# A change to a kernel

A Trainium2 kernel in raw Bass. Each change is traced through the code before it is run; then its result is given, and at the end why.

## The reference

~~~python
import numpy as np
import jax
import jax.numpy as jnp
def _softmax(x, axis=-1):
    return jax.nn.softmax(x, axis=axis)
def _gelu(x):
    return jax.nn.gelu(x, approximate=True)
def _silu(x):
    return jax.nn.silu(x)
def _sigmoid(x):
    return jax.nn.sigmoid(x)
def _layernorm(x, axis=-1, eps=1e-5):
    m = jnp.mean(x, axis=axis, keepdims=True)
    v = jnp.var(x, axis=axis, keepdims=True)
    return (x - m) / jnp.sqrt(v + eps)
def _scatter_add(tgt, idx, src, axis=0):
    return tgt.at[idx].add(src)
def _segment_sum(src, seg, n):
    return jax.ops.segment_sum(src, seg, n)
kernel_name = 'mk_adj_preln_d1_adj_256_915fe2'
def setup_inputs(seed: int = 0):
    np.random.seed(seed)
    _w = jnp.asarray
    def _rec_inputs():
        import jax
        import jax.numpy as jnp
        _gk = jax.random.key(seed)
        x = -0.0005207 + 1.001 * jax.random.normal(jax.random.fold_in(_gk, 1), (8192, 256), jnp.float32)
        _w = (1.0 + jnp.arange(8192, dtype=jnp.float32)) ** -0.5
        _w = _w / _w.mean()
        _pij = jnp.clip(0.00195312 * _w[:, None] * _w[None, :], 0.0, 1.0)
        _a = jax.random.uniform(jax.random.fold_in(_gk, 2), (8192, 8192)) < _pij
        adj = _a.astype(jnp.int32)
        return x, adj
    x, adj = _rec_inputs()
    def _L0_gnn_setup():
        import jax, jax.numpy as jnp
        import numpy as np
        N, D = (8192, 256)
        NEG_BIG = -9000000000000000.0
        key = jax.random.key(seed)
        k1, k2, k3 = jax.random.split(key, 3)
        h = jax.random.normal(k1, (N, D), dtype=jnp.float32)
        adj = jax.random.randint(k2, (N, N), 0, 2, dtype=jnp.int32)
        bound = np.sqrt(6.0 / (2 * D + 1)).astype(np.float32)
        a = jax.random.uniform(k3, (2 * D, 1), dtype=jnp.float32, minval=-bound, maxval=bound)
        return {'h': h, 'adj': adj, 'a': a}
    _L0_gnn_all = _L0_gnn_setup()
    _L0_gnn_in = {k: v for k, v in _L0_gnn_all.items() if k in ('a', )}
    del _L0_gnn_all
    return {
        "x": x,
        "adj": adj,
        "L0_gnn_a": _L0_gnn_in["a"],
    }
def reference(x, adj, L0_gnn_a):
    import jax
    import jax.numpy as jnp
    def _L0_gnn_ref(h, adj, a):
        import jax, jax.numpy as jnp
        import numpy as np
        N, D = (8192, 256)
        NEG_BIG = -9000000000000000.0
        d = h.shape[1]
        h1 = h @ a[:d]
        h2 = h @ a[d:]
        e = jax.nn.leaky_relu(h1 + h2.T, negative_slope=0.01)
        attention = jnp.where(adj > 0, e, NEG_BIG)
        attention = jax.nn.softmax(attention, axis=1)
        return attention @ h
    h = jnp.maximum(_layernorm(x, axis=-1), 0.0)
    x = x + _L0_gnn_ref(h, adj, L0_gnn_a)
    return x
_drawn_inputs = setup_inputs
def setup_inputs(seed=0):
    import zlib
    import numpy as np
    out = dict(_drawn_inputs(seed))
    spreads = {}
    factors = {}
    for name, (base, spread) in spreads.items():
        noise = np.random.default_rng([zlib.crc32(name.encode()), seed]).standard_normal(out[name].shape)
        drawn = base * np.exp(spread * noise) if base else spread * noise
        out[name] = jnp.asarray(drawn.astype(out[name].dtype))
    for name, factor in factors.items():
        out[name] = (out[name] * factor).astype(out[name].dtype)
    return out
~~~

## The kernel

This version passes the check below. Parts that the changes do not touch are left out, as marked.

~~~python
import concourse.bass as bass
from concourse import mybir
from contextlib import ExitStack
from collections import namedtuple
Visit = namedtuple("Visit", "v n0 b c0 its prev pb f pa make phase made nxt head tail")
def masked_graph_attention(nc, x, adj, a, out):
    f32, f32r, i32, i8 = mybir.dt.float32, mybir.dt.float32r, mybir.dt.int32, mybir.dt.int8
    f8 = mybir.dt.float8e5
    ALU = mybir.AluOpType
    ACT = mybir.ActivationFunctionType
    ds = bass.ds
    P = 128
    N, D = x.shape
    G = 4
    BLK = P * G
    NB = N // BLK
    NT = N // P
    CI, PI = 2, 4
    NTOT = NB * NB // CI
    PAIR = 2 * BLK
    WC = D + 2
    HL, LL = 4, 2
    TAIL = 6
    EPS = 1e-5
    SLOPE = 0.01
    HEADROOM = 35.0
    Q = NB // 4
    SH = NB // 2
    NPART = 3 * SH
    NFIN = 2 * SH
    WIDE = NB // CI
    x_w = x.rearrange("(c p e) d -> c p e d", p=P, e=G)
# ... lines 33 to 36 left out
    part = nc.dram_tensor("part_sums", (SH, P, G, WC), f32, kind="Internal").ap()
    r_dram = nc.dram_tensor("r_rows", (NB, BLK), f32, kind="Internal").ap()
    r_cols = r_dram.rearrange("c (p e) -> c p e", e=G)
    ctx = ExitStack()
    with ctx:
        def sb(name, shape, dt):
            return ctx.enter_context(nc.sbuf_tensor(name, shape, dt))
        def pb(name, shape, dt):
            return ctx.enter_context(nc.psum_tensor(name, shape, dt))
        def sem(name):
            return ctx.enter_context(nc.semaphore(name))
        h_hi = sb("h_hi", [P, NT, WC], f32r)
        h_lo = sb("h_lo", [P, NT, D], f32r)
# ... lines 50 to 54 left out
        W = sb("W", [P, 2, PAIR], f32)
        w_hi = sb("w_hi", [P, HL, PAIR], f32r)
        w_lo = sb("w_lo", [P, LL, PAIR], f32r)
        r_rep = sb("r_rep", [P, 2, BLK], f32)
        ident = sb("ident", [P, P], f32)
        ones = sb("ones", [P, P], f32)
        xb = sb("xb", [P, G, D], f32)
        xo = sb("xo", [P, G, WC], f32)
        hq = sb("hq", [P, G, D], f32)
        hb = sb("hb", [P, G, D], f32)
        stage = sb("stage", [P, G, WC], f32)
        hsum = sb("hsum", [P, D], f32)
        hmean, hshare = hb[:, 0, :], hb[:, 1, :]
        x_bufs = [xb[:, :, :], xo[:, :, 0:D]]
        h_bufs = [hb[:, :, :], stage[:, :, 0:D]]
        prior = xo[:, :, :]
        r_all = sb("r_all", [P, NT], f32)
        g_all = sb("g_all", [P, NT], f32)
        q4 = sb("q4", [P, CI, G], f32)
        bst = sb("bst", [P, CI, G, 6], f32)
        mv = sb("mv", [P, CI, G, 2], f32)
# ... lines 76 to 81 left out
        anorm = sb("anorm", [P, 2], f32)
        nshift = sb("nshift", [P, 2], f32)
        nn = sb("nn", [P, 1], f32)
        dsum = sb("dsum", [P, G], f32)
        eps = sb("eps", [P, G], f32)
        half = sb("half", [P, 2], f32)
# ... lines 88 to 91 left out
        T = pb("T", [P, CI, BLK], f32)
        T8 = T[:, :, :].rearrange("p c w -> p (c w)").bitcast(i8).rearrange("p (c i e) -> p c e i", c=CI, e=G)
        a_ps = pb("a_ps", [P, 2 * D], f32)
        hs_ps = pb("hs_ps", [P, 512], f32)
        hs_acc = hs_ps[:, 0:D]
        r_first = acc[:, G - 1, :]
        s_a = sem("a_loaded")
        s_aps = sem("a_in_psum")
        s_adj = [sem(f"adj_loaded{i}") for i in range(CI)]
        s_x = [sem("x_even_loaded"), sem("x_odd_loaded")]
        s_xres = sem("x_rows_of_block_loaded")
        s_xlast = sem("x_of_last_block_loaded")
        s_tail = sem("last_block_step")
        s_rd = sem("r_stored")
        s_rr = sem("r_rep_loaded")
        s_r0 = sem("r_rep_first_ready")
        s_lay = sem("r_first_laid_out")
        s_const = sem("constants_ready")
        s_pool = sem("pool_step")
# ... lines 111 to 114 left out
        s_hq = sem("h_scaled")
# ... lines 116 to 135 left out
        s_z = sem("normed_tiles")
        s_dot = sem("row_sums_done")
        s_ex = sem("exps_ready")
        s_hsum = sem("h_summed_by_tensor")
        s_hs = sem("h_summed_by_pool")
        s_hm = sem("h_total_ready")
        s_hh = sem("h_hi_ready")
        s_hl = sem("h_lo_ready")
        s_ns = sem("nshift_ready")
        s_mean = sem("h_mean_ready")
        block = ctx.enter_context(nc.Block())
        def run(eng, steps, h_made=None, h_summed=None):
            def visit(V):
                if V.its == 2:
                    steps(V, V.n0, V.c0, True, False, False)
                    steps(V, V.n0 + 1, V.c0 + CI, False, True, True)
                else:
# ... lines 153 to 156 left out
                    steps(V, V.n0 + V.its - 1, V.c0 + (V.its - 1) * CI, False, False, True)
            def quarter(v, q, prev, make=None, phase=None, made=None, nxt=None, head=False, turn=False):
                visit(Visit(v=v, n0=2 * v, b=v - SH * q, c0=Q * q, its=Q // CI, prev=prev,
                            pb=SH - 1 if turn else v - 1 - SH * q, f=None,
                            pa=v - SH - 1, make=make, phase=phase, made=made,
                            nxt=v + 1 - SH * q if nxt is None else nxt,
                            head=head, tail=False))
            def finals(m, prev):
                n0 = 2 * NPART + (2 + WIDE) * m
                visit(Visit(v=NPART + 2 * m, n0=n0, b=m, c0=NB - Q, its=Q // CI, prev=prev, pb=m + SH - 1, f=2 * m - 1,
                            pa=2 * SH - 1, make=None, phase=None, made=None, nxt=m + SH,
                            head=False, tail=False))
                tail = isinstance(m, int) and m == SH - 1
                visit(Visit(v=NPART + 2 * m + 1, n0=n0 + 2, b=m + SH, c0=0, its=WIDE, prev="rest", pb=m, f=2 * m,
                            pa=2 * SH + m, make=None, phase=None, made=None, nxt=None if tail else m + 1,
                            head=False, tail=tail))
            def two(j, q1, q2, prev1, prev2, nxt=None):
                quarter(5 + 2 * j, q1, prev1, make=SH + j, phase="early", made=SH - 1 + j, nxt=nxt)
                quarter(6 + 2 * j, q2, prev2, make=SH + j, phase="late", turn=q2 != q1)
# ... lines 176 to 198 left out
        def _(sp):
            def load_x(c, parity, wait):
                if wait:
                    sp.wait_ge(s_z, G * (c - 1))
                sp.dma_start(x_bufs[parity], x_w[c]).then_inc(s_x[parity], 16)
            def load_more_x(c):
                sp.wait_ge(s_z, G * c)
                if isinstance(c, int) and c == Q:
                    sp.wait_ge(s_dot, 2 * G * Q + 2)
                sp.sem_inc(s_lgate, 1)
                sp.dma_start(x_bufs[0], x_w[c]).then_inc(s_x[0], 16)
            def load_adj(b, c, n, kc, wait):
                if wait:
                    sp.wait_ge(s_mask, n * CI + kc - 1)
                    sp.sem_inc(s_lgate, 1)
                sp.dma_start(adj_in[:, kc, :, :], adj_v[b, :, :, ds(c * BLK, BLK)]).then_inc(s_adj[kc], 16)
            def load_r(V):
                if V.head:
                    sp.wait_ge(s_aps, 1)
                    sp.wait_ge(s_dot, 2 * G * (Q - 1) + 2)
                    sp.wait_ge(s_rd, 16 * 2)
                else:
                    sp.wait_ge(s_rd, 16 * (V.nxt + 1))
                    sp.sem_inc(s_lgate, 1)
                    sp.wait_ge(s_w, PI * V.n0)
                    sp.sem_inc(s_lgate, 1)
                    sp.wait_ge(s_rr, 16 * V.v)
                sp.sem_inc(s_lgate, 1)
                sp.dma_start(r_rep[:, (V.v + 1) % 2, :], r_dram[ds(V.nxt, 1), :].partition_broadcast(P)).then_inc(
                    s_rr, 16)
            def steps(V, n, c, first, second, last):
                if V.head and first:
                    load_x(0, 0, False)
                    sp.dma_start(r_rep[:, 1, :], a_row.partition_broadcast(P)).then_inc(s_a, 16)
                    load_x(1, 1, False)
                for kc in range(CI):
                    if V.head and not first:
                        load_x(c + kc, kc, True)
                    load_adj(V.b, c + kc, n, kc, not (V.head and first))
                    if V.phase in ("early", "whole") and first and kc == 0:
                        load_more_x(V.make)
                    if V.nxt is not None and last and kc == (1 if V.head else 0):
                        load_r(V)
            run(sp, steps)
            sp.wait_ge(s_mask, NTOT * CI - 1)
            sp.dma_start(x_last, x_t[NB - 1]).then_inc(s_xlast, 16)
            for t in range(G):
                sp.wait_ge(s_tail, TAIL * (t + 1))
                sp.dma_start(out_t[NB - 1][:, t, :], x_last[:, t, :]).then_inc(s_out, 16)
            sp.wait_ge(s_out, 16 * (NFIN - 1 + G))
        @block.gpsimd
        def _(pool):
            nc.gpsimd.memset(ident[:], 0.0).then_inc(s_pool, 1)
            nc.gpsimd.memset(ones[:], 1.0)
            nc.gpsimd.memset(mhalf[:], -0.5)
            nc.gpsimd.memset(half[:], 0.5)
            nc.gpsimd.memset(eps[:], EPS)
            nc.gpsimd.memset(zeros[:], 0.0)
            nc.gpsimd.memset(hsum[:], 0.0).then_inc(s_hs, 1)
            pool.wait_ge(s_pool, 1)
            nc.gpsimd.affine_select(out=ident[:], in_=ident[:], compare_op=ALU.not_equal, fill=1.0, base=0,
                                    pattern=[[-1, P]], channel_multiplier=1).then_inc(s_const, 1)
            pool.wait_ge(s_const, 1)
            pool.wait_ge(s_dot, 2)
            nc.gpsimd.tensor_tensor(nshift[:], anorm[:], half[:], ALU.pow).then_inc(s_pool, 1)
            pool.wait_ge(s_pool, 2)
            nc.gpsimd.tensor_scalar(anorm[:], nshift[:], -float(D) ** 0.5, HEADROOM,
                                    ALU.mult, ALU.add).then_inc(s_pool, 1)
            pool.wait_ge(s_pool, 3)
            nc.gpsimd.tensor_scalar(nn[:], anorm[:, 0:1], anorm[:, 1:2], 0.0, ALU.min, ALU.min).then_inc(s_ns, 1)
            def norm(c, parity):
                pool.wait_ge(s_st, c + 1)
                if not isinstance(c, int) or c > 1:
                    pool.wait_ge(s_z, G * (c - 1) if isinstance(c, int) and c < Q else G * c)
                nc.gpsimd.tensor_tensor(rstd[:, parity, :], mv[:, parity, :, 1], eps[:], ALU.add).then_inc(s_pool, 1)
                if not isinstance(c, int) or c > 0:
                    pool.wait_ge(s_rs, c)
                nc.gpsimd.tensor_tensor(nmean[:], zeros[:], mv[:, parity, :, 0], ALU.subtract)
                pool.wait_ge(s_pool, 2 * c + 4)
                nc.gpsimd.tensor_tensor(rstd[:, parity, :], rstd[:, parity, :], mhalf[:], ALU.pow).then_inc(s_pool, 1)
                pool.wait_ge(s_pool, 2 * c + 5)
                nc.gpsimd.tensor_tensor(shift[:, parity, :], nmean[:], rstd[:, parity, :], ALU.mult).then_inc(s_rs, 1)
            def scale_h(c, parity):
                h = h_bufs[parity]
                pool.wait_ge(s_z, G * (c + 1))
                pool.wait_ge(s_ex, c + 1)
                if not isinstance(c, int) or c > 0:
                    pool.wait_ge(s_hl, c)
                pool.sem_inc(s_pgate, 1)
                for e in range(G):
                    last = nc.gpsimd.tensor_scalar(hq[:, e, :], h[:, e, :], q4[:, parity, e:e + 1], 1.0,
                                                   ALU.mult, ALU.mult)
                last.then_inc(s_hq, 1)
            def sum_rows(c):
                for e in range(G):
                    pool.wait_ge(s_hs, G * (c - Q) + e + 1)
                    nc.gpsimd.tensor_tensor(hsum[:], hsum[:], hb[:, e, :], ALU.add).then_inc(s_hs, 1)
            def rest_h(c, parity):
                pool.wait_ge(s_hh, c + 1)
                pool.wait_ge(s_hq, c + 1)
                tiles = ds(G * c, G)
                for e in range(G):
                    tile = ds(G * c + e, 1)
                    nc.gpsimd.tensor_tensor(h_lo[:, tile, 0:D], hq[:, e:e + 1, :], h_hi[:, tile, 0:D].bitcast(f32),
                                            ALU.subtract)
                nc.gpsimd.tensor_tensor(h_hi[:, tiles, D + 1:WC],
                                        q4[:, parity, :].rearrange("p (e o) -> p e o", o=1),
                                        h_hi[:, tiles, D:D + 1].bitcast(f32), ALU.subtract).then_inc(s_hl, 1)
            def add_prior(V):
                pool.wait_ge(s_prior, 16 * (V.pa + 1))
                pool.wait_ge(s_free, G * V.v)
                for t in range(G):
                    last = nc.gpsimd.tensor_tensor(stage[:, t, :], stage[:, t, :], prior[:, t, :], ALU.add)
                last.then_inc(s_add, 1)
            def finish(f, t):
                i = G * f + t
                if t == 0:
                    pool.wait_ge(s_xres, 16 * (f + 1))
                pool.wait_ge(s_y, i + 1)
                nc.gpsimd.tensor_tensor(xb[:, t, :], xb[:, t, :], stage[:, t, 0:D], ALU.add).then_inc(s_fin, 1)
                pool.wait_ge(s_fin, i + 1)
                nc.gpsimd.tensor_tensor(xb[:, t, :], xb[:, t, :], hshare, ALU.add).then_inc(s_o, 1)
            def steps(V, n, c, first, second, last):
                if V.head and first:
                    norm(0, 0)
                    norm(1, 1)
                    scale_h(0, 0)
                    rest_h(0, 0)
                if V.head:
                    for kc in range(CI):
                        if c + kc + 2 < Q:
                            norm(c + kc + 2, kc)
                        if c + kc + 1 < Q:
                            scale_h(c + kc + 1, (kc + 1) % CI)
                            rest_h(c + kc + 1, (kc + 1) % CI)
                if V.made is not None and first:
                    scale_h(V.made, 0)
                    sum_rows(V.made)
                if V.prev in ("added", "rest") and first:
                    add_prior(V)
                if V.phase in ("early", "whole") and first:
                    norm(V.make, 0)
                if V.made is not None and first:
                    rest_h(V.made, 0)
                if V.prev in ("full", "rest") and second:
                    for t in range(G):
                        finish(V.f, t)
            run(pool, steps)
        @block.scalar
        def _(act):
            def h_rows(c, parity, tiles):
                h = h_bufs[parity]
                xs = x_bufs[parity]
                if 0 in tiles:
                    act.wait_ge(s_rs, c + 1)
                    if isinstance(c, int) and c < Q:
                        if c > 1:
                            act.wait_ge(s_hl, c - 1)
                            act.wait_ge(s_hsum, c - 1)
                    else:
                        act.wait_ge(s_hq, c)
                        act.wait_ge(s_hh, c)
                        if isinstance(c, int) and c == Q:
                            act.wait_ge(s_hsum, Q)
                        else:
                            act.wait_ge(s_hs, G * (c - Q) + 1)
                for e in tiles:
                    nc.scalar.activation(h[:, e, :], xs[:, e, :], ACT.Relu, bias=shift[:, parity, e:e + 1],
                                         scale=rstd[:, parity, e:e + 1]).then_inc(s_z, 1)
            def exps(c, parity):
                k = ds(G * c, G)
                act.wait_ge(s_dot, 2 * G * (c + 1) + 2)
                if isinstance(c, int) and c < Q:
                    if c == 0:
                        act.wait_ge(s_ns, 1)
                    if c > 1:
                        act.wait_ge(s_hl, c - 1)
                else:
                    act.wait_ge(s_hl, c)
                nc.scalar.activation(r_all[:, k], h12[:, parity, 0, :], ACT.Exp, bias=nn[:], scale=1.0 - SLOPE)
                nc.scalar.activation(g_all[:, k], h12[:, parity, 1, :], ACT.Exp, bias=nn[:], scale=SLOPE - 1.0)
                nc.scalar.activation(q4[:, parity, :], h12[:, parity, 1, :], ACT.Exp, bias=nn[:]).then_inc(s_ex, 1)
            def store_r(c):
                act.wait_ge(s_ex, c + 1)
                if not isinstance(c, int) or c > 0:
                    act.wait_ge(s_rd, 16 * c)
                act.dma_start(r_cols[c], r_all[:, ds(G * c, G)]).then_inc(s_rd, 16)
            def round_h(c, parity, tiles):
                h = h_bufs[parity]
                if 0 in tiles:
                    act.wait_ge(s_z, G * (c + 1))
                    act.wait_ge(s_ex, c + 1)
                for e in tiles:
                    nc.scalar.activation(h_hi[:, ds(G * c + e, 1), 0:D], h[:, e:e + 1, :], ACT.Copy,
                                         scale=q4[:, parity, e:e + 1])
                if G - 1 in tiles:
                    nc.scalar.activation(h_hi[:, ds(G * c, G), D:D + 1],
                                         q4[:, parity, :].rearrange("p (e o) -> p e o", o=1), ACT.Copy).then_inc(s_hh, 1)
            def convert(n, kc, wait):
                act.wait_ge(s_adj[kc], 16 * (n + 1))
                if wait:
                    act.wait_ge(s_T, n * CI + kc - 1)
                act.sem_inc(s_gate, 1)
                nc.scalar.activation(mask8[:, kc, :, :].rearrange("p t j -> p (t j)"),
                                     adj_in[:, kc, :, :].rearrange("p t j -> p (t j)"),
                                     ACT.Sign, bias=mhalf[:, 0:1], scale=1.0, saturate=False).then_inc(s_mask, 1)
            def round_w(g, k, wait):
                act.wait_ge(s_w, g + 1)
                if wait:
                    act.wait_ge(s_used, g + 1 - HL)
                nc.scalar.activation(w_hi[:, k % HL, :], W[:, k % 2, :], ACT.Relu).then_inc(s_hi, 1)
            def evacuate(V):
                if V.prev in ("first", "added"):
                    if isinstance(V.v, int) and V.v == 1:
                        act.wait_ge(s_hl, Q)
                        act.wait_ge(s_hsum, Q)
                    else:
# ... lines 416 to 420 left out
                for t in range(G):
                    if t < G - 1:
                        act.wait_ge(s_acc, (G - 1) * (V.v - 1) + t + 1)
                    else:
                        act.wait_ge(s_used, PI * V.n0)
                    nc.scalar.activation(stage[:, t, :], acc[:, t, 0:WC], ACT.Copy).then_inc(s_free, 1)
            def store_part(V):
                if V.prev == "first":
                    act.wait_ge(s_free, G * V.v)
                    act.dma_start(part[V.pb], stage[:, :, :]).then_inc(s_part, 16)
                else:
                    act.wait_ge(s_add, V.pa + 1)
                    act.dma_start(part[V.pb], stage[:, :, :]).then_inc(s_part, 16)
            def load_prior(V):
                if isinstance(V.pa, int) and V.pa == 0:
                    act.wait_ge(s_z, G * Q)
                else:
                    act.wait_ge(s_add, V.pa)
                act.wait_ge(s_part, 16 * (V.pa + 1))
                act.dma_start(prior, part[V.pb]).then_inc(s_prior, 16)
            def load_x_again(V):
                if isinstance(V.f, int) and V.f == 0:
                    act.wait_ge(s_z, G * NB)
                else:
                    act.wait_ge(s_out, 16 * V.f)
                act.dma_start(xb[:, :, :], x_t[V.pb]).then_inc(s_xres, 16)
            def normalise(f, t):
                i = G * f + t
                if t == 0:
                    act.wait_ge(s_rinv, f + 1)
                if not isinstance(f, int) or i > 0:
                    act.wait_ge(s_o, i)
                nc.scalar.activation(stage[:, t, 0:D], stage[:, t, 0:D], ACT.Copy, scale=rinv[:, t:t + 1])
                nc.scalar.activation(hshare, hmean, ACT.Copy, scale=zrow[:, t:t + 1]).then_inc(s_y, 1)
            def store_out(V):
                act.wait_ge(s_o, G * (V.f + 1))
                act.dma_start(out_t[V.pb], xb[:, :, :]).then_inc(s_out, 16)
            def start_step(V, c, k):
                kc = k // 2
                if k % 2 == 0 and c + 2 < Q:
                    h_rows(c + 2, kc, range(G))
                if k % 2 == 1 and c + 1 < Q:
                    exps(c + 1, (kc + 1) % CI)
                    round_h(c + 1, (kc + 1) % CI, range(G))
                    store_r(c + 1)
            def side_work(V, k):
                if V.made is not None:
                    if k == 0:
                        round_h(V.made, 0, [0, 1])
                    if k == 2:
                        round_h(V.made, 0, [2, 3])
                        store_r(V.made)
                if V.prev is not None:
                    if k == 1:
                        evacuate(V)
                if V.phase == "whole":
                    if k == 3:
                        h_rows(V.make, 0, [0, 1])
                    if k == 4:
                        h_rows(V.make, 0, [2, 3])
                if V.phase == "early":
                    if k == 6:
                        h_rows(V.make, 0, [0, 1])
                    if k == 7:
                        h_rows(V.make, 0, [2, 3])
                if V.phase in ("whole", "late") and k == 7:
                    exps(V.make, 0)
                if V.prev in ("first", "added") and k == 4:
                    store_part(V)
                if V.prev in ("added", "rest") and k == 0:
                    load_prior(V)
                if V.prev in ("full", "rest"):
                    if k == 2:
                        load_x_again(V)
                    if 3 <= k < 3 + G:
                        normalise(V.f, k - 3)
                    if k == 7:
                        store_out(V)
            def steps(V, n, c, first, second, last):
                if V.head and first:
                    act.wait_ge(s_a, 16)
                    nc.scalar.activation(a_ps[:, :], r_rep[:, 1, :], ACT.Copy).then_inc(s_aps, 1)
                    act.wait_ge(s_const, 1)
                    h_rows(0, 0, range(G))
                    convert(0, 0, False)
                    h_rows(1, 1, range(G))
                    exps(0, 0)
                    act.wait_ge(s_lay, 1)
                    nc.scalar.activation(r_rep[:, 0, :], r_first, ACT.Copy).then_inc(s_r0, 1)
                    round_h(0, 0, range(G))
                    store_r(0)
                for k in range(PI):
                    kc = k // 2
                    if V.head:
                        round_w(n * PI + k, k, not first)
                    if k % 2 == 0 and not (V.tail and last and kc == 1):
                        convert(n + (kc + 1) // CI, (kc + 1) % CI, not (V.head and first and kc == 0))
                    if not V.head:
                        round_w(n * PI + k, k, True)
                    if V.head:
                        start_step(V, c + kc, k)
                    if first:
                        side_work(V, k)
                    if second:
                        side_work(V, PI + k)
            def mean():
                act.wait_ge(s_hm, 1)
                act.wait_ge(s_hl, NB)
                nc.scalar.activation(hmean, hs_acc, ACT.Copy, scale=1.0 / N).then_inc(s_mean, 1)
            run(act, steps, h_summed=mean)
        @block.vector
        def _(dve):
            def stats(c, parity, loaded, tiles):
                xs = x_bufs[parity]
                if 0 in tiles:
                    dve.wait_ge(s_x[parity], 16 * loaded)
                    if not isinstance(c, int) or c > 1:
                        dve.wait_ge(s_rs, c - 1 if isinstance(c, int) and c < Q else c)
                for e in tiles:
                    last = nc.vector.bn_stats(bst[:, parity, e, :], xs[:, e, :])
                if G - 1 in tiles:
                    last.then_inc(s_bn, 1)
                    dve.wait_ge(s_bn, c + 1)
                    dve.sem_inc(s_vgate, 1)
                    for e in range(G):
                        last = nc.vector.bn_aggr(mv[:, parity, e, :], bst[:, parity, e, :])
                    last.then_inc(s_st, 1)
            def scores(c, parity, tiles):
                h = h_bufs[parity]
                early = isinstance(c, int) and c < Q
                out = [xo[:, 0, 0:D], xo[:, 1, 0:D]]
                if early:
                    out = [xb[:, 0, :], xb[:, 1, :]] if c == Q - 1 else [r_rep[:, 1, 0:D], r_rep[:, 1, D:2 * D]]
                if 0 in tiles:
                    if early:
                        if c > 1:
                            dve.wait_ge(s_ex, c - 1)
                    else:
                        dve.wait_ge(s_ex, c)
                for e in tiles:
                    dve.wait_ge(s_z, G * c + e + 1)
                    for j in range(2):
                        dve.wait_ge(s_dot, 2 * G * c + 2 * e + j + 1)
                        nc.vector.scalar_tensor_tensor(out[j], h[:, e, :], 1.0, a_ps[:, j * D:(j + 1) * D],
                                                       ALU.mult, ALU.mult, accum_out=h12[:, parity, j, e:e + 1]
                                                       ).then_inc(s_dot, 1)
            def weights(V, c, c_tot, g, k, wait):
                dve.wait_ge(s_T, c_tot + 1)
                if wait:
                    dve.wait_ge(s_lo, g - 1)
                for u in range(2):
                    e = 2 * (k % 2) + u
                    last = nc.vector.scalar_tensor_tensor(W[:, k % 2, u * BLK:(u + 1) * BLK], r_rep[:, V.v % 2, :],
                                                          g_all[:, ds(G * c + e, 1)], T8[:, k // 2, e, :],
                                                          ALU.max, ALU.mult)
                last.then_inc(s_w, 1)
            def subtract(g, k, wait):
                dve.wait_ge(s_hi, g + 1)
                if wait:
                    dve.wait_ge(s_used, g + 1 - LL)
                nc.vector.scalar_tensor_tensor(w_lo[:, k % LL, :], W[:, k % 2, :], 0.0, w_hi[:, k % HL, :].bitcast(f32),
                                               ALU.max, ALU.subtract).then_inc(s_lo, 1)
            def denominators(V):
                if V.prev == "rest":
# ... lines 585 to 588 left out
                if not isinstance(f, int) or f > 0:
                    dve.wait_ge(s_y, G * f)
                nc.vector.tensor_tensor(dsum[:], stage[:, :, D], stage[:, :, D + 1], ALU.add).then_inc(s_den, 1)
                dve.wait_ge(s_den, 3 * f + 1)
                nc.vector.tensor_scalar(zrow[:], dsum[:], 0.0, None, ALU.is_equal).then_inc(s_den, 1)
                dve.wait_ge(s_den, 3 * f + 2)
                nc.vector.tensor_tensor(den[:], zrow[:], dsum[:], ALU.add).then_inc(s_den, 1)
                dve.wait_ge(s_den, 3 * f + 3)
                nc.vector.reciprocal(rinv[:], den[:]).then_inc(s_rinv, 1)
            dve.wait_ge(s_a, 16)
            for j in range(2):
                nc.vector.scalar_tensor_tensor(stage[:, j, 0:D], r_rep[:, 1, j * D:(j + 1) * D], 1.0,
                                               r_rep[:, 1, j * D:(j + 1) * D], ALU.mult, ALU.mult,
                                               accum_out=anorm[:, j:j + 1]).then_inc(s_dot, 1)
            stats(0, 0, 1, range(G))
            stats(1, 1, 1, range(G))
            dve.wait_ge(s_aps, 1)
            scores(0, 0, range(G))
            dve.wait_ge(s_r0, 1)
            def side_work(V, k):
                if V.phase == "whole":
                    if k == 1:
                        stats(V.make, 0, V.make - 1, [0, 1])
                    if k == 2:
                        stats(V.make, 0, V.make - 1, [2, 3])
                    if k >= 4:
                        scores(V.make, 0, [k - 4])
                if V.phase == "early" and 1 <= k <= 4:
                    stats(V.make, 0, V.make - 1, [k - 1])
                if V.phase == "late" and k >= 4:
                    if k == 4 and V.prev == "added":
                        dve.wait_ge(s_add, V.pa + 1)
                    scores(V.make, 0, [k - 4])
                if V.prev in ("full", "rest") and k == 3:
                    denominators(V)
            def steps(V, n, c, first, second, last):
                if first and not V.head:
                    dve.wait_ge(s_rr, 16 * V.v)
                for k in range(PI):
                    kc = k // 2
                    g = n * PI + k
                    if V.head:
                        m = c + kc
                        dve.wait_ge(s_ex, m + 1)
                        weights(V, m, n * CI + kc, g, k, not (first and k < 2))
                        if k % 2 == 0 and m + 2 < Q:
                            stats(m + 2, kc, m // 2 + 2, range(G))
                        if m + 1 < Q:
                            scores(m + 1, (kc + 1) % CI, [0, 1] if k % 2 == 0 else [2, 3])
                        subtract(g, k, not (first and k < LL))
                    else:
                        if not (isinstance(V.v, int) and V.v == 1 and first and k < 2):
                            subtract(g - 2, (k + 2) % 4, True)
                        if first:
                            side_work(V, k)
                        if second:
                            side_work(V, PI + k)
                        weights(V, c + kc, n * CI + kc, g, k, True)
# ... lines 647 to 652 left out
            for t in range(G):
                if t < G - 1:
                    dve.wait_ge(s_acc, (G - 1) * (NPART + NFIN - 1) + t + 1)
                else:
                    dve.wait_ge(s_used, NTOT * PI)
                col = slice(t, t + 1)
                nc.vector.tensor_scalar(dsum[:, col], acc[:, t, D:D + 1], acc[:, t, D + 1:WC], None,
                                        ALU.add).then_inc(s_tail, 1)
                dve.wait_ge(s_tail, TAIL * t + 1)
                nc.vector.tensor_scalar(zrow[:, col], dsum[:, col], 0.0, None, ALU.is_equal).then_inc(s_tail, 1)
                dve.wait_ge(s_tail, TAIL * t + 2)
                nc.vector.tensor_tensor(den[:, col], zrow[:, col], dsum[:, col], ALU.add).then_inc(s_tail, 1)
                nc.vector.scalar_tensor_tensor(x_last[:, t, :], hmean, zrow[:, col], x_last[:, t, :],
                                               ALU.mult, ALU.add).then_inc(s_tail, 1)
# ... lines 667 to 672 left out
        def _(pe):
            pe.wait_ge(s_const, 1)
            def transpose_mask(n, kc, wait):
                g = n * CI + kc
                pe.wait_ge(s_mask, g + 1)
                if wait:
                    pe.wait_ge(s_w, 2 * (g - 1))
                for t in range(G):
                    last = nc.tensor.transpose(T[:, kc, t * P:(t + 1) * P], mask_words[:, kc, t, :], ident[:])
                last.then_inc(s_T, 1)
            def lay_out_first_r():
                pe.wait_ge(s_ex, 1)
                cells = r_first.rearrange("p (q e) -> p e q", e=G)
                for e in range(G):
                    last = nc.tensor.transpose(cells[:, e, :], r_all[:, e:e + 1].to_broadcast([P, P]), ident[:])
                last.then_inc(s_lay, 1)
            def sum_h(c, parity):
                h = h_bufs[parity]
                pe.wait_ge(s_z, G * (c + 1))
                for e in range(G):
                    last = nc.tensor.matmul(hs_acc, ones[:], h[:, e, :], start=c == 0 and e == 0,
                                            stop=False, skip_group_check=True)
                last.then_inc(s_hsum, 1)
            def add_row_sums():
                pe.wait_ge(s_hs, G * (NB - Q) + 1)
                nc.tensor.matmul(hs_acc, ones[:], hsum[:], start=False, stop=True,
                                 skip_group_check=True).then_inc(s_hm, 1)
            def products(V, c, g, k, start, stop):
                pe.wait_ge(s_hi, g + 1)
                pe.wait_ge(s_lo, g + 1)
                for t in range(G):
                    if start and not V.head:
                        pe.wait_ge(s_free, G * (V.v - 1) + t + 1)
                    for u in range(2):
                        tile = G * c + 2 * (k % 2) + u
                        cols = slice(u * BLK + t * P, u * BLK + (t + 1) * P)
                        rhs_hi = h_hi[:, ds(tile, 1), :].rearrange("p o w -> p (o w)")
                        rhs_lo = h_lo[:, ds(tile, 1), :].rearrange("p o w -> p (o w)")
                        nc.tensor.matmul(acc[:, t, 0:WC], w_hi[:, k % HL, cols], rhs_hi,
                                         start=start and u == 0, stop=False)
                        nc.tensor.matmul(acc[:, t, 0:D], w_hi[:, k % HL, cols], rhs_lo, start=False, stop=False)
                        last = nc.tensor.matmul(acc[:, t, 0:WC], w_lo[:, k % LL, cols], rhs_hi,
                                                start=False, stop=stop and u == 1)
                    if stop and t < G - 1:
                        last.then_inc(s_acc, 1)
                last.then_inc(s_used, 1)
            def steps(V, n, c, first, second, last):
                if V.head and first:
                    transpose_mask(0, 0, False)
                    lay_out_first_r()
                    sum_h(0, 0)
                    transpose_mask(0, 1, False)
                    sum_h(1, 1)
                if first and not V.head and V.its == 2:
                    pe.wait_ge(s_hl, V.c0 + Q)
                for k in range(PI):
                    kc = k // 2
                    if V.head:
                        pe.wait_ge(s_hl, c + kc + 1)
                    products(V, c + kc, n * PI + k, k, first and k == 0, last and k == PI - 1)
                    if k % 2 == 0 and not (V.tail and last):
                        transpose_mask(n + 1, kc, True)
                    if V.head and k % 2 == 1 and c + kc + 2 < Q:
                        sum_h(c + kc + 2, kc)
            run(pe, steps, h_made=add_row_sums)
_INS = ['x', 'adj', 'L0_gnn_a']
def kernel(**inputs):
    import numpy as _np
    import concourse.bacc as _bacc
    from concourse import mybir as _mybir
    from concourse.bass_utils import run_bass_kernel_spmd as _run
    nc = _bacc.Bacc("TRN2", target_bir_lowering=False, num_devices=1)
    arrays, args = {}, []
    for name in _INS:
        v = _np.ascontiguousarray(inputs[name])
        arrays[f"in_{name}_dram"] = v
        args.append(nc.dram_tensor(f"in_{name}_dram", v.shape, _mybir.dt.from_np(v.dtype), kind="ExternalInput").ap())
    shape = inputs["x"].shape
    args.append(nc.dram_tensor("out_dram", shape, _mybir.dt.from_np(_np.dtype("float32")), kind="ExternalOutput").ap())
    masked_graph_attention(nc, *args)
    r = _run(nc, [arrays], core_ids=[0])
    return r.results[0]["out_dram"]
~~~

## The check

Each version is built for the chip and then run in the instruction-level simulator with its race detector on. The run must end, and the outputs must be finite and agree with the reference within bounds. A version can fail by a data race, a semaphore race, a deadlock, NaN or inf, wrong values, a read of memory that it has not written, or a refusal by the build. The simulator fills memory that was never written with NaN and refuses most reads of bytes that still belong to an earlier tile.

## Change 1, to the kernel above

~~~diff
--- before.py
+++ after.py
@@ -66,6 +66,7 @@
         hsum = sb("hsum", [P, D], f32)
         hmean, hshare = hb[:, 0, :], hb[:, 1, :]
         x_bufs = [xb[:, :, :], xo[:, :, 0:D]]
+        x_ahead = W[:, 1, :].rearrange("p (e d) -> p e d", e=G)
         h_bufs = [hb[:, :, :], stage[:, :, 0:D]]
         prior = xo[:, :, :]
         r_all = sb("r_all", [P, NT], f32)
@@ -99,6 +100,7 @@
         s_aps = sem("a_in_psum")
         s_adj = [sem(f"adj_loaded{i}") for i in range(CI)]
         s_x = [sem("x_even_loaded"), sem("x_odd_loaded")]
+        s_xa = sem("x_ahead_loaded")
         s_xres = sem("x_rows_of_block_loaded")
         s_xlast = sem("x_of_last_block_loaded")
         s_tail = sem("last_block_step")
@@ -141,6 +143,8 @@
         s_hm = sem("h_total_ready")
         s_hh = sem("h_hi_ready")
         s_hl = sem("h_lo_ready")
+        s_h0 = sem("first_h_hi_tiles")
+        s_l0 = sem("first_h_lo_tiles")
         s_ns = sem("nshift_ready")
         s_mean = sem("h_mean_ready")
         block = ctx.enter_context(nc.Block())
@@ -234,6 +238,8 @@
                 for kc in range(CI):
                     if V.head and not first:
                         load_x(c + kc, kc, True)
+                    if V.head and first and kc == 1:
+                        sp.dma_start(x_ahead, x_w[2]).then_inc(s_xa, 16)
                     load_adj(V.b, c + kc, n, kc, not (V.head and first))
                     if V.phase in ("early", "whole") and first and kc == 0:
                         load_more_x(V.make)
@@ -259,13 +265,6 @@
             nc.gpsimd.affine_select(out=ident[:], in_=ident[:], compare_op=ALU.not_equal, fill=1.0, base=0,
                                     pattern=[[-1, P]], channel_multiplier=1).then_inc(s_const, 1)
             pool.wait_ge(s_const, 1)
-            pool.wait_ge(s_dot, 2)
-            nc.gpsimd.tensor_tensor(nshift[:], anorm[:], half[:], ALU.pow).then_inc(s_pool, 1)
-            pool.wait_ge(s_pool, 2)
-            nc.gpsimd.tensor_scalar(anorm[:], nshift[:], -float(D) ** 0.5, HEADROOM,
-                                    ALU.mult, ALU.add).then_inc(s_pool, 1)
-            pool.wait_ge(s_pool, 3)
-            nc.gpsimd.tensor_scalar(nn[:], anorm[:, 0:1], anorm[:, 1:2], 0.0, ALU.min, ALU.min).then_inc(s_ns, 1)
             def norm(c, parity):
                 pool.wait_ge(s_st, c + 1)
                 if not isinstance(c, int) or c > 1:
@@ -274,10 +273,31 @@
                 if not isinstance(c, int) or c > 0:
                     pool.wait_ge(s_rs, c)
                 nc.gpsimd.tensor_tensor(nmean[:], zeros[:], mv[:, parity, :, 0], ALU.subtract)
-                pool.wait_ge(s_pool, 2 * c + 4)
+                step = 2 if isinstance(c, int) and c == 0 else 2 * c + 4
+                pool.wait_ge(s_pool, step)
                 nc.gpsimd.tensor_tensor(rstd[:, parity, :], rstd[:, parity, :], mhalf[:], ALU.pow).then_inc(s_pool, 1)
-                pool.wait_ge(s_pool, 2 * c + 5)
+                pool.wait_ge(s_pool, step + 1)
                 nc.gpsimd.tensor_tensor(shift[:, parity, :], nmean[:], rstd[:, parity, :], ALU.mult).then_inc(s_rs, 1)
+            def shift_of_exps():
+                pool.wait_ge(s_dot, 2)
+                nc.gpsimd.tensor_tensor(nshift[:], anorm[:], half[:], ALU.pow).then_inc(s_pool, 1)
+                pool.wait_ge(s_pool, 4)
+                nc.gpsimd.tensor_scalar(anorm[:], nshift[:], -float(D) ** 0.5, HEADROOM,
+                                        ALU.mult, ALU.add).then_inc(s_pool, 1)
+                pool.wait_ge(s_pool, 5)
+                nc.gpsimd.tensor_scalar(nn[:], anorm[:, 0:1], anorm[:, 1:2], 0.0, ALU.min, ALU.min).then_inc(s_ns, 1)
+            def first_rest_h():
+                pool.wait_ge(s_hq, 1)
+                pool.wait_ge(s_h0, 1)
+                nc.gpsimd.tensor_tensor(h_hi[:, 0:G, D + 1:WC], q4[:, 0, :].rearrange("p (e o) -> p e o", o=1),
+                                        h_hi[:, 0:G, D:D + 1].bitcast(f32), ALU.subtract)
+                for e in range(G):
+                    if e < G - 1:
+                        pool.wait_ge(s_h0, e + 2)
+                    else:
+                        pool.wait_ge(s_hh, 1)
+                    nc.gpsimd.tensor_tensor(h_lo[:, e:e + 1, 0:D], hq[:, e:e + 1, :], h_hi[:, e:e + 1, 0:D].bitcast(f32),
+                                            ALU.subtract).then_inc(s_hl if e == G - 1 else s_l0, 1)
             def scale_h(c, parity):
                 h = h_bufs[parity]
                 pool.wait_ge(s_z, G * (c + 1))
@@ -321,16 +341,18 @@
             def steps(V, n, c, first, second, last):
                 if V.head and first:
                     norm(0, 0)
+                    shift_of_exps()
                     norm(1, 1)
                     scale_h(0, 0)
-                    rest_h(0, 0)
-                if V.head:
-                    for kc in range(CI):
-                        if c + kc + 2 < Q:
-                            norm(c + kc + 2, kc)
-                        if c + kc + 1 < Q:
-                            scale_h(c + kc + 1, (kc + 1) % CI)
-                            rest_h(c + kc + 1, (kc + 1) % CI)
+                    first_rest_h()
+                    norm(2, 0)
+                    scale_h(1, 1)
+                    rest_h(1, 1)
+                    norm(3, 1)
+                if V.head and not first:
+                    for m in (2, 3):
+                        scale_h(m, m % CI)
+                        rest_h(m, m % CI)
                 if V.made is not None and first:
                     scale_h(V.made, 0)
                     sum_rows(V.made)
@@ -352,6 +374,8 @@
                 if 0 in tiles:
                     act.wait_ge(s_rs, c + 1)
                     if isinstance(c, int) and c < Q:
+                        if c == 2:
+                            act.wait_ge(s_x[0], 32)
                         if c > 1:
                             act.wait_ge(s_hl, c - 1)
                             act.wait_ge(s_hsum, c - 1)
@@ -394,6 +418,15 @@
                 if G - 1 in tiles:
                     nc.scalar.activation(h_hi[:, ds(G * c, G), D:D + 1],
                                          q4[:, parity, :].rearrange("p (e o) -> p e o", o=1), ACT.Copy).then_inc(s_hh, 1)
+            def first_round_h(tiles):
+                if 0 in tiles:
+                    act.wait_ge(s_z, G)
+                    act.wait_ge(s_ex, 1)
+                    nc.scalar.activation(h_hi[:, 0:G, D:D + 1], q4[:, 0, :].rearrange("p (e o) -> p e o", o=1),
+                                         ACT.Copy).then_inc(s_h0, 1)
+                for e in tiles:
+                    nc.scalar.activation(h_hi[:, e:e + 1, 0:D], hb[:, e:e + 1, :], ACT.Copy,
+                                         scale=q4[:, 0, e:e + 1]).then_inc(s_hh if e == G - 1 else s_h0, 1)
             def convert(n, kc, wait):
                 act.wait_ge(s_adj[kc], 16 * (n + 1))
                 if wait:
@@ -455,14 +488,32 @@
             def store_out(V):
                 act.wait_ge(s_o, G * (V.f + 1))
                 act.dma_start(out_t[V.pb], xb[:, :, :]).then_inc(s_out, 16)
-            def start_step(V, c, k):
-                kc = k // 2
-                if k % 2 == 0 and c + 2 < Q:
-                    h_rows(c + 2, kc, range(G))
-                if k % 2 == 1 and c + 1 < Q:
-                    exps(c + 1, (kc + 1) % CI)
-                    round_h(c + 1, (kc + 1) % CI, range(G))
-                    store_r(c + 1)
+            def begin():
+                act.wait_ge(s_a, 16)
+                nc.scalar.activation(a_ps[:, :], r_rep[:, 1, :], ACT.Copy).then_inc(s_aps, 1)
+                act.wait_ge(s_const, 1)
+                h_rows(0, 0, range(G))
+                convert(0, 0, False)
+                exps(0, 0)
+                h_rows(1, 1, [0, 1])
+                act.wait_ge(s_lay, 1)
+                nc.scalar.activation(r_rep[:, 0, :], r_first, ACT.Copy).then_inc(s_r0, 1)
+                first_round_h([0, 1])
+            def head_chunk(m):
+                round_w(2 * m, 2 * m % PI, 2 * m >= HL)
+                if m == 0:
+                    first_round_h([2, 3])
+                    store_r(0)
+                if m + 1 < Q:
+                    h_rows(m + 1, (m + 1) % CI, [2, 3])
+                convert((m + 1) // CI, (m + 1) % CI, m > 0)
+                round_w(2 * m + 1, (2 * m + 1) % PI, 2 * m + 1 >= HL)
+                if m + 1 < Q:
+                    exps(m + 1, (m + 1) % CI)
+                    if m + 2 < Q:
+                        h_rows(m + 2, m % CI, [0, 1])
+                    round_h(m + 1, (m + 1) % CI, range(G))
+                    store_r(m + 1)
             def side_work(V, k):
                 if V.made is not None:
                     if k == 0:
@@ -498,27 +549,16 @@
                         store_out(V)
             def steps(V, n, c, first, second, last):
                 if V.head and first:
-                    act.wait_ge(s_a, 16)
-                    nc.scalar.activation(a_ps[:, :], r_rep[:, 1, :], ACT.Copy).then_inc(s_aps, 1)
-                    act.wait_ge(s_const, 1)
-                    h_rows(0, 0, range(G))
-                    convert(0, 0, False)
-                    h_rows(1, 1, range(G))
-                    exps(0, 0)
-                    act.wait_ge(s_lay, 1)
-                    nc.scalar.activation(r_rep[:, 0, :], r_first, ACT.Copy).then_inc(s_r0, 1)
-                    round_h(0, 0, range(G))
-                    store_r(0)
+                    begin()
+                if V.head:
+                    for m in (c, c + 1):
+                        head_chunk(m)
+                    return
                 for k in range(PI):
                     kc = k // 2
-                    if V.head:
-                        round_w(n * PI + k, k, not first)
                     if k % 2 == 0 and not (V.tail and last and kc == 1):
-                        convert(n + (kc + 1) // CI, (kc + 1) % CI, not (V.head and first and kc == 0))
-                    if not V.head:
-                        round_w(n * PI + k, k, True)
-                    if V.head:
-                        start_step(V, c + kc, k)
+                        convert(n + (kc + 1) // CI, (kc + 1) % CI, True)
+                    round_w(n * PI + k, k, True)
                     if first:
                         side_work(V, k)
                     if second:
@@ -531,9 +571,13 @@
         @block.vector
         def _(dve):
             def stats(c, parity, loaded, tiles):
-                xs = x_bufs[parity]
+                ahead = isinstance(c, int) and c == 2
+                xs = x_ahead if ahead else x_bufs[parity]
                 if 0 in tiles:
-                    dve.wait_ge(s_x[parity], 16 * loaded)
+                    if ahead:
+                        dve.wait_ge(s_xa, 16)
+                    else:
+                        dve.wait_ge(s_x[parity], 16 * loaded)
                     if not isinstance(c, int) or c > 1:
                         dve.wait_ge(s_rs, c - 1 if isinstance(c, int) and c < Q else c)
                 for e in tiles:
@@ -595,15 +639,16 @@
                 nc.vector.tensor_tensor(den[:], zrow[:], dsum[:], ALU.add).then_inc(s_den, 1)
                 dve.wait_ge(s_den, 3 * f + 3)
                 nc.vector.reciprocal(rinv[:], den[:]).then_inc(s_rinv, 1)
+            stats(0, 0, 1, range(G))
             dve.wait_ge(s_a, 16)
             for j in range(2):
                 nc.vector.scalar_tensor_tensor(stage[:, j, 0:D], r_rep[:, 1, j * D:(j + 1) * D], 1.0,
                                                r_rep[:, 1, j * D:(j + 1) * D], ALU.mult, ALU.mult,
                                                accum_out=anorm[:, j:j + 1]).then_inc(s_dot, 1)
-            stats(0, 0, 1, range(G))
             stats(1, 1, 1, range(G))
             dve.wait_ge(s_aps, 1)
             scores(0, 0, range(G))
+            stats(2, 0, 2, range(G))
             dve.wait_ge(s_r0, 1)
             def side_work(V, k):
                 if V.phase == "whole":
@@ -631,10 +676,10 @@
                         m = c + kc
                         dve.wait_ge(s_ex, m + 1)
                         weights(V, m, n * CI + kc, g, k, not (first and k < 2))
-                        if k % 2 == 0 and m + 2 < Q:
-                            stats(m + 2, kc, m // 2 + 2, range(G))
                         if m + 1 < Q:
                             scores(m + 1, (kc + 1) % CI, [0, 1] if k % 2 == 0 else [2, 3])
+                        if g == 2:
+                            stats(3, 1, 2, range(G))
                         subtract(g, k, not (first and k < LL))
                     else:
                         if not (isinstance(V.v, int) and V.v == 1 and first and k < 2):
@@ -721,19 +766,24 @@
                     transpose_mask(0, 0, False)
                     lay_out_first_r()
                     sum_h(0, 0)
-                    transpose_mask(0, 1, False)
-                    sum_h(1, 1)
                 if first and not V.head and V.its == 2:
                     pe.wait_ge(s_hl, V.c0 + Q)
                 for k in range(PI):
                     kc = k // 2
-                    if V.head:
-                        pe.wait_ge(s_hl, c + kc + 1)
+                    m = c + kc
+                    if V.head and m == 0 and k == 0:
+                        pe.wait_ge(s_l0, 2)
+                    elif V.head:
+                        pe.wait_ge(s_hl, m + 1)
                     products(V, c + kc, n * PI + k, k, first and k == 0, last and k == PI - 1)
-                    if k % 2 == 0 and not (V.tail and last):
+                    if k % 2 == 0 and V.head:
+                        transpose_mask((m + 1) // CI, (m + 1) % CI, m > 0)
+                    elif k % 2 == 0 and not (V.tail and last):
                         transpose_mask(n + 1, kc, True)
-                    if V.head and k % 2 == 1 and c + kc + 2 < Q:
-                        sum_h(c + kc + 2, kc)
+                    if V.head and k % 2 == 1 and m + 1 < Q:
+                        sum_h(m + 1, (m + 1) % CI)
+                    if V.head and k % 2 == 1 and m + 1 == Q:
+                        transpose_mask(n + 1, 1, True)
             run(pe, steps, h_made=add_row_sums)
 _INS = ['x', 'adj', 'L0_gnn_a']
 def kernel(**inputs):
~~~

### Trace

1. Hunks in order. `x_ahead` names `W[:, 1, :]`. Semaphores `s_xa`, `s_h0`, `s_l0` are added. SP gains a load of `x_w[2]` into `x_ahead`. Pool moves the `nn` work into `shift_of_exps` after `norm(0)`, renumbers `s_pool`, adds `first_rest_h` and lists its head work explicitly. ACT adds a wait on `s_x[0]`, `first_round_h`, `begin` and `head_chunk`. DVE makes `stats(0)` first, `stats(2)` early from `x_ahead`, and `stats(3)` at g = 2. PE moves the second mask transpose and the `sum_h` calls, and starts on `s_l0`.

2. Constants: N = 8192, BLK = 512, NB = 16, Q = 4, and the head has two steps, n = 0 and 1. PAIR = 1024 and G*D = 1024, so `x_ahead` fills exactly one 4 KiB half of `W` with fp32. No SBUF or PSUM tensor is added. The bodies of `run` and `visit` are partly left out; that the head carries no `made`, `prev` or `phase` is taken from the DVE head branch, which never calls `side_work`.

3. Can `x_ahead` collide with weights? The writer is the DMA with `.then_inc(s_xa, 16)`. The reader is `stats(2, 0, 2, range(G))` behind `dve.wait_ge(s_xa, 16)`. The first weights into `W[:, 1]` are at g = 1. Before that, `stats(2)` waits `s_bn >= 3`, which its last `bn_stats` raises, so both the DMA and the reads are complete. No `round_w` reads that half before `s_w >= 2`.

4. ACT still reads chunk 2 from `xb`. Who puts it there? `load_x(2, 0, True)` waits `s_z >= 4`, after `h_rows(0)`; the `s_rs` behind it also closes `stats(0)`. `stats(2)` no longer proves this DMA, and `if c == 2: act.wait_ge(s_x[0], 32)` does. Load 2 cannot be issued until load 0 is consumed, so 32 is unambiguous. `scores(3)` scribbles on `xb[:, 0:2]` only after `s_z >= 13`, when all of `h_rows(2)` has completed. Chunk 4 then makes `s_x[0]` 48, the value `stats(4)` asks for with loaded = 3.

5. `s_pool`: the memset gives 1; `norm(0)` gives 2 and 3 with waits 2 and 3; `shift_of_exps` gives 4 and 5 with waits 4 and 5; `norm(1)` gives 6 and 7 with waits 6 and 7; `norm(2)` starts at 8 = 2*2+4. The constants `eps`, `zeros`, `mhalf` and `half` precede the `affine_select` behind `s_const >= 1`, and each core works through Pool instructions in order on its own partitions.

6. The removed `s_dot >= 2` before `norm(0)` used to protect `stage`, where DVE writes the squares of a and where `h_rows(1)` writes. Is that lost? `h_rows(1, 1, [0, 1])` waits `s_rs >= 2`, from `norm(1)`, which follows `shift_of_exps` and its `pool.wait_ge(s_dot, 2)`. `h_rows(0)` writes `hb`, which DVE does not touch there. Closed.

7. Statistics buffers: `stats(2)` waits `s_rs >= 1`, so `norm(0)` has read `mv` parity 0. `stats(3)` waits `s_rs >= 2` and `s_x[1] >= 32`. `norm(2)` rewrites `rstd`/`shift` parity 0 after `s_z >= 4`, and `norm(3)` rewrites parity 1 after `s_z >= 8`. Splitting `h_rows(1)` around `round_w(0)` does not weaken that, since 8 counts both halves.

8. First tiles. ACT raises `s_h0` to 1 for column D, 2 for tile 0, 3 for tile 1 and 4 for tile 2; tile 3 raises `s_hh`. Pool waits 1 before column D+1, then 2, 3, 4 and `s_hh >= 1`. It raises `s_l0` for tiles 0 to 2 and `s_hl` for tile 3, after `s_hq >= 1`. Product k = 0 reads only tiles 0 and 1, behind `s_l0 >= 2`. Each Pool core wrote D+1 earlier than those differences, and completion requires all cores, so D+1 is covered too. Product k = 1 reads tiles 2 and 3 behind `s_hl >= 1`. ACT may write 0:D while Pool writes D+1, but those bytes are disjoint.

9. Start-up for a cycle. ACT's `begin` needs `s_dot >= 10` and `s_ns`, neither of which needs later ACT work: of ACT's work `scores(0)` needs only `s_aps` and `s_z` 1 to 4. PE needs `s_mask >= 1` from `convert(0, 0)`, then `s_ex >= 1`, and lays out r. DVE's `stats(2)` needs DMA and `norm(0)`. ACT makes `s_z` 6 and `s_r0`; DVE makes `s_w` 1, scores tiles 0 and 1 of chunk 1, and after `s_hi >= 1` subtracts. PE's product g = 0 then has `s_l0`, `s_hi` and `s_lo`. `r_first` in `acc[:, 3]` was copied before `round_w(0)`, so product 0 cannot overwrite it early.

10. Rest of step 0. `head_chunk(0)` finishes tiles 2 and 3, making `s_hh` 1 and `s_z` 8, then `convert(0, 1)` makes `s_mask` 2, which PE's moved `transpose_mask(0, 1, False)` needs. `exps(1)` needs `s_dot >= 18`, given by `scores(1)`. `h_rows(2, [0, 1])` needs `s_rs >= 3`: Pool gets there after `first_rest_h`, whose `s_hh` was already issued. SP needs only `s_z >= 4` for chunk 2. `round_h(1)` follows, so `rest_h(1)` gives `s_hl` 2.

11. Chunk 1: DVE's g = 2 needs `s_T >= 2`, then `s_z >= 10`, present from chunk 0. `stats(3)` needs SP past `load_adj(2)` with `s_mask >= 1` and `load_x(3)` with `s_z >= 8`; both hold. ACT's `round_w(2)` feeds `subtract(2)`, `h_rows(2, [2, 3])` gives 12, and `exps(2)` gets 26. `h_rows(3, [0, 1])` needs `s_rs >= 4` from `norm(3)`, which Pool issues before `scale_h(2)`. It also waits `s_hl >= 2` and `s_hsum >= 2`, freeing the old `stage`; `sum_h(1)` follows product g = 1. No loop closes.

12. Step 1: `round_w(4, 0, True)` waits `s_used >= 1`. `scores(3)` gets `s_z` 14 from chunk 1 and 16 from `head_chunk(2)`. Converts run (0,0), (0,1), (1,0), (1,1), (2,0), and the next visit starts at (2,1). PE transposes have g = 1 after m = 0, then 2, 3, 4, and `transpose_mask(2, 1)` gives g = 5. Waits `s_w` 2, 4, 6, 8 free each T bank, and the next visit continues at g = 6. ACT's `s_T` waits 1, 2, 3 free `mask8`. `load_r` waits `s_dot >= 26`, past the last scratch use of `r_rep[:, 1]`.

13. PSUM: T slots are one 2 KiB bank each, and PE writes one only after the weights reading it. `sum_h` starts its bank once, at c = 0, and then accumulates chunks 1, 2, 3 in order. The new operands keep the old kinds: GpSimd and ScalarE on SBUF.

14. Nothing found. The riskiest access is product k = 0 on tiles 0 and 1 while Pool and ACT are still filling the group; `pe.wait_ge(s_l0, 2)` closes it through `s_h0 >= 3`. The early use of `W[:, 1, :]` is closed by `s_xa` and `s_bn`. The forecast is a pass, with the residual risk in the omitted lines and in how finely the race detector treats interleaved columns.

Verdict before the run: it passes the check (chance of passing: 88 in 100).

### Result

The version passed the check. It also gave the right result on a Trainium2 chip.

## Why change 1 passed

A near version failed with a data race:

~~~text
RaceCondition: Single-core race (core 0)
READ(xb) without proper synchronization with prior op WRITE(xb) that updates x_even_loaded to 32, but this READ only waited on x_even_loaded >= 16. The prior op is SDMA packets on HWDGE queue of SP (qSPDynamicHW) engines 0,1,2,3,4,5,6,7,8,9,10,11,12,13,14,15 (#6 on engine 0).
Prior Instruction I-59 :  SP DMACopy wait:S[normed_tiles]>=4 out=[dt.float32@xb_set:[[1024, 128], [1, 1024]]] in=[dt.float32@in_x_dram_set+262144:[[1024, 128], [1, 1024]]] queue=qSPDynamicHW mode=Copy oob_is_err=True cce_op=AluOpType.bypass single_packet=False ant_dge_precooked=True  update:S[x_even_loaded]+=16
[cut]
~~~

From that version to this one:

~~~diff
--- before.py
+++ after.py
@@ -375,4 +375,6 @@
                     act.wait_ge(s_rs, c + 1)
                     if isinstance(c, int) and c < Q:
+                        if c == 2:
+                            act.wait_ge(s_x[0], 32)
                         if c > 1:
                             act.wait_ge(s_hl, c - 1)
~~~

The weak place is chunk 2 of x, which now exists twice. `stats(2, 0, 2, range(G))` reads `x_ahead` behind `dve.wait_ge(s_xa, 16)`, while `h_rows(2, ...)` still reads `xb`, filled by `load_x(2, 0, True)`.

In the kernel before the change, `stats(2)` itself waited `s_x[0] >= 32`. ACT inherited that order through `s_st`, `norm(2)` and `act.wait_ge(s_rs, c + 1)`. With the statistics moved to `x_ahead`, the chain proves only `s_xa`, and on `s_x[0]` nothing beyond the 16 that `stats(0)` waited for. The line that restores the order is `if c == 2: act.wait_ge(s_x[0], 32)`.

The near version lacks exactly those two lines. Its message names the SP DMA I-59, with `wait:S[normed_tiles]>=4`, updating `x_even_loaded` to 32, and a READ of `xb` that had waited only for 16. The reader is cut off; it is likely the first Relu of `h_rows(2, [0, 1])`.

The deciding rule comes from the message and the DMA skill page: the full increment of a DMA shows that its data has landed, a lower count does not, and this READ had waited only for 16 where the load brings 32. The reused half `W[:, 1, :]` is safe because `stats(2)` waits `s_bn >= 3` before the g = 1 weights are issued. The near version on a chip: not run.

The trace in hindsight. The forecast was right. Step 4 decided it: it saw that `stats(2)` "no longer proves this DMA" and named the ACT wait for 32, the very line the near version lacks.

Recounted and found to hold: the `s_pool` values 2 to 8, `s_h0` 1 to 4, the `s_dot` thresholds 10, 18 and 26, the `s_z` values, the convert order and the transposes g = 1 to 5. 

Step 2 rested on the partly omitted `run` for the head having no `made`, `prev` or `phase`. The result settles step 14's doubts for this kernel: the race detector accepts the interleaved column writes, and the omitted lines hide no failure.

To carry over. When one reader of a DMA-loaded buffer is moved to a second copy, check every reader left on the first buffer: any that was ordered only through the moved reader needs a new order behind that load, for example its own wait for that load's full count.
